# A change to a kernel

A Trainium2 kernel in Tile for eight cores. Each change is traced through the code before it is run; then its result is given, and at the end why.

## The inputs

From the reference program:

~~~python
kernel_name = 'mk_early_fusion_d1_tok_img2048_r4_7557e0'
~~~

The reference program's inputs, by name, type and shape, before any split over the cores:

~~~text
x: bfloat16 [64, 64, 64, 2]
txt: bfloat16 [64, 77, 512]
L0_tok_A: bfloat16 [64, 64, 64, 2]
L0_tok_B: bfloat16 [64, 64, 2]
L0_tok_log_dt: bfloat16 [64, 1]
L0_attn_w_qkv: bfloat16 [768, 512]
L0_attn_b_qkv: bfloat16 [768]
L0_attn_w_out: bfloat16 [512, 512]
L0_attn_b_out: bfloat16 [512]
L0_ffn_weight: bfloat16 [512, 512]
L0_ffn_bias: bfloat16 [512]
~~~

## The kernel

This version passes the check below. Parts that the changes do not touch are left out, as marked.

~~~python
from concourse import mybir
from concourse.masks import make_identity
from concourse.kernels.custom_comms.mesh import tile_mesh_alltoall_device
F32 = mybir.dt.float32
BF16 = mybir.dt.bfloat16
ALU = mybir.AluOpType
ACTF = mybir.ActivationFunctionType
AX = mybir.AxisListType
NC = 8
HL = 8
NB = 8
D = 512
ST = 64
SX = 77
S = ST + SX
NTXT = NB * SX
TXT_TILES = [(0, 128), (128, 128), (256, 128), (384, 128), (512, 104)]
GROUPS = [list(range(NC))]
def input_shard_spec():
    c = ("core_a", "core_b", "hbm")
    return {
        "x": (None, c, None, None),
        "txt": (c, None, None),
# ... lines 24 to 27 left out
def kernel(tc, ins, outs):
    nc = tc.nc
    out = outs[0][:, :, :]
    ins = {k: v[tuple([slice(None)] * len(v.shape))] for k, v in ins.items()}
    V, A, G, PE, SY = nc.vector, nc.scalar, nc.gpsimd, nc.tensor, nc.sync
    from contextlib import ExitStack
    with ExitStack() as ctx:
        ctx.enter_context(nc.allow_non_contiguous_dma(reason="small strided loads"))
        ctx.enter_context(nc.allow_low_precision(reason="bf16 operands of fp32 accumulations"))
        cst = ctx.enter_context(tc.sbuf_pool(name="cst", bufs=1))
        wk = ctx.enter_context(tc.sbuf_pool(name="wk", bufs=2))
        big = ctx.enter_context(tc.sbuf_pool(name="big", bufs=1))
        mm = ctx.enter_context(tc.psum_pool(name="mm", bufs=2))
        sh = ctx.enter_context(tc.sbuf_pool(name="sh", bufs=1))
        early = ExitStack()
        tk = early.enter_context(tc.sbuf_pool(name="tk", bufs=1))
        warm = cst.tile([128, 1], F32, name="warm")
        V.memset(warm[:], 0.0)
        A.activation(warm[:], warm[:], ACTF.Exp)
        ldt = cst.tile([128, HL], BF16, name="ldt")
        SY.dma_start(out=ldt[:], in_=ins["L0_tok_log_dt"].rearrange("h o -> o h").broadcast_to([128, HL]))
        Araw = tk.tile([128, HL, ST, 2], BF16, name="Araw")
        a_src = ins["L0_tok_A"].rearrange("h i j c -> i h j c")
        SY.dma_start(out=Araw[0:64], in_=a_src)
        SY.dma_start(out=Araw[64:128], in_=a_src)
        Braw = tk.tile([HL, ST, 2], BF16, name="Braw")
        SY.dma_start(out=Braw[:], in_=ins["L0_tok_B"])
        Craw = tk.tile([64, HL, ST, 2], BF16, name="Craw")
        A.dma_start(out=Craw[:], in_=ins["x"])
        txt = []
        tflat = ins["txt"].rearrange("b t d -> (b t) d")
        for k, (o, n) in enumerate(TXT_TILES):
            t = big.tile([128, D], BF16, name=f"txt{k}")
            SY.dma_start(out=t[:n], in_=tflat[o:o + n])
            txt.append(t)
        wq = sh.tile([128, 6, D], BF16, name="wq", offset=0)
        A.dma_start(out=wq[:], in_=ins["L0_attn_w_qkv"].rearrange("(m p) d -> p m d", p=128))
        wf = sh.tile([128, 4, D], BF16, name="wf", offset=6144)
        SY.dma_start(out=wf[:], in_=ins["L0_ffn_weight"].rearrange("(m p) d -> p m d", p=128))
        wo = sh.tile([128, 4, D], BF16, name="wo", offset=10240)
        SY.dma_start(out=wo[:], in_=ins["L0_attn_w_out"].rearrange("(m p) d -> p m d", p=128))
        bq = cst.tile([128, 6], BF16, name="bq")
        bsrc = ins["L0_attn_b_qkv"]
        for j in range(4):
            for pr in range(2):
                SY.dma_start(out=bq[32 * j:32 * j + 32, pr:4:2],
                             in_=bsrc[0:512].rearrange("(h j p r) -> j p r h", h=2, j=4, p=2)[j, pr])
        SY.dma_start(out=bq[:, 4:6], in_=bsrc[512:768].rearrange("(m p) -> p m", p=128))
        bvx = cst.tile([128, 2, 2], BF16, name="bvx")
        for j in range(4):
            for par in range(2):
                r0 = 32 * j + 16 * par
                SY.dma_start(out=bvx[r0:r0 + 16, :, 0], in_=bsrc[640:768].rearrange("(h j d) -> j d h", h=2, d=16)[j])
        brow = cst.tile([1, 2, D], BF16, name="brow")
        SY.dma_start(out=brow[:, 0, :], in_=ins["L0_attn_b_out"].unsqueeze(0))
        SY.dma_start(out=brow[:, 1, :], in_=ins["L0_ffn_bias"].unsqueeze(0))
        idb = cst.tile([128, 128], BF16, name="idb")
        make_identity(nc, idb[:])
# ... lines 86 to 89 left out
        ones1 = cst.tile([1, 128], BF16, name="ones1")
        V.memset(ones1[:], 1.0)
        with tc.psum_pool(name="tokp", bufs=1) as tp:
            dt = cst.tile([128, HL], F32, name="dt")
            A.activation(dt[:], ldt[:], ACTF.Exp)
            sgf = cst.tile([128, HL], F32, name="sgf")
            V.tensor_scalar(sgf[:], dt[:], 0.5, None, op0=ALU.mult)
# ... lines 97 to 100 left out
            for k, e in ((0, V), (1, G)):
                e.tensor_tensor(sI[k][:], idb[:].unsqueeze(1).to_broadcast([128, HL, 128]),
                                shl[:, k, :].unsqueeze(2).to_broadcast([128, HL, 128]), op=ALU.mult)
            Ab = tk.tile([128, HL, 128], BF16, name="Ab")
            V.tensor_copy(Ab[0:64, :, 0:64], Araw[0:64, :, :, 0])
            A.mul(Ab[0:64, :, 64:128], Araw[0:64, :, :, 1], -1.0)
            V.tensor_copy(Ab[64:128, :, 0:64], Araw[64:128, :, :, 1])
            A.copy(Ab[64:128, :, 64:128], Araw[64:128, :, :, 0])
# ... lines 109 to 112 left out
            def mmq(ps, pairs, start):
                n = len(pairs)
                for q in range(4):
                    for j, (l, r) in enumerate(pairs):
                        PE.matmul(ps[:, q, :], l(q), r(q), start=(start and q == 0 and j == 0),
                                  stop=(j == n - 1), skip_group_check=True)
# ... lines 119 to 122 left out
            for k in range(2):
                scaled(k, 0)
                gateA = A.copy(GTb[:, 4 * k:4 * k + 4, :], WTp[k][:])
                gate = V.tensor_copy(Gb[:, 4 * k:4 * k + 4, :], Wp[k][:])
            Bre = tk.tile([HL, 2, ST], BF16, name="Bre")
            V.tensor_copy(Bre[:], Braw[:].rearrange("h n c -> h c n"))
            bps = mm.tile([128, HL], BF16, name="bps", tag="mm")
            PE.transpose(bps[:], Bre[:].rearrange("h c n -> h (c n)"), idb[:HL, :HL])
            Bv = tk.tile([128, HL], BF16, name="Bv")
            V.tensor_copy(Bv[:], bps[:])
            Cre = tk.tile([64, HL, 2, ST], BF16, name="Cre")
            G.tensor_copy(Cre[:, :, 0, :], Craw[:, :, :, 0])
            G.tensor_scalar(Cre[:, :, 1, :], Craw[:, :, :, 1], -1.0, None, op0=ALU.mult)
            CT = tk.tile([128, HL, NC, 4, NB], BF16, name="CT")
            cps = mm.tile([128, HL, 64], BF16, name="cps", tag="mm")
            for h in range(HL):
                PE.transpose(cps[:, h, :], Cre[:, h, :, :].rearrange("p c n -> p (c n)"), idb[:64, :64])
            A.copy(CT[:, :, :, 0, :].rearrange("p h r c -> p (h r) c"),
                   cps[:].rearrange("p h (r c) -> p (h r) c", c=NB))
            def square(src, srcT, nm):
                Hb = tk.tile([128, HL, 128], BF16, name=f"{nm}b")
                HTb = tk.tile([128, HL, 128], BF16, name=f"{nm}Tb")
                for k in range(2):
                    h0 = 4 * k
                    p1 = tp.tile([128, 4, 128], F32, name="hp", tag="th", bufs=2)
                    mmq(p1, [(lambda q: srcT[:, h0 + q, :], lambda q: src[:, h0 + q, :])], True)
                    V.tensor_copy(Hb[:, h0:h0 + 4, :], p1[:])
                    p2 = tp.tile([128, 4, 128], F32, name="hp", tag="th", bufs=2)
                    mmq(p2, [(lambda q: src[:, h0 + q, :], lambda q: srcT[:, h0 + q, :])], True)
                    A.copy(HTb[:, h0:h0 + 4, :], p2[:])
                return Hb, HTb
            def times(Fb, FTb, Hb, HTb):
                for k in range(2):
                    h0 = 4 * k
                    mmq(Wp[k], [(lambda q: FTb[:, h0 + q, :], lambda q: Hb[:, h0 + q, :]),
                                (lambda q: idb[:], lambda q: Hb[:, h0 + q, :])], False)
                    mmq(WTp[k], [(lambda q: Fb[:, h0 + q, :], lambda q: HTb[:, h0 + q, :]),
                                 (lambda q: idb[:], lambda q: HTb[:, h0 + q, :])], False)
            H1, H1T = square(Gb, GTb, "H1")
            for k in range(2):
                scaled(k, 1)
            times(Gb, GTb, H1, H1T)
            H2, H2T = square(H1, H1T, "H2")
            Fb = tk.tile([128, HL, 128], BF16, name="Fb")
            FTb = tk.tile([128, HL, 128], BF16, name="FTb")
            for k in range(2):
                V.tensor_copy(Fb[:, 4 * k:4 * k + 4, :], Wp[k][:])
                A.copy(FTb[:, 4 * k:4 * k + 4, :], WTp[k][:])
            times(Fb, FTb, H2, H2T)
            Xb = tk.tile([128, HL, 128], BF16, name="Xb")
            kS = tk.tile([128, NC, 4, NB, HL], BF16, name="kS")
            def kblock(i):
                kp = tp.tile([128, HL, NC, NB], F32, name="kp", tag="th", bufs=2)
                for h in range(HL):
                    PE.matmul(kp[:, h], Xb[:, h, :], CT[:, h, :, i, :], start=h == 0, stop=True, skip_group_check=True)
                if i == 3:
                    V.tensor_copy(kS[:, 0:4, i].rearrange("p r c h -> p h r c"), kp[:, :, 0:4])
                    A.copy(kS[:, 4:8, i].rearrange("p r c h -> p h r c"), kp[:, :, 4:8])
                else:
                    (A.copy)(kS[:, :, i].rearrange("p r c h -> p h r c"), kp[:])
            for j in range(8):
                Wb = tk.tile([128, HL, 128], BF16, name="Wb", tag="Wb", bufs=2)
                WTs = tk.tile([128, HL, 128], BF16, name="WTs", tag="WTs", bufs=2)
                for k in range(2):
                    h0 = 4 * k
                    V.tensor_copy(Wb[:, h0:h0 + 4, :], Wp[k][:])
                    if j < 7:
                        A.mul(WTs[:, h0:h0 + 4, :], WTp[k][:], float(2 ** j))
                        mmq(Wp[k], [(lambda q: WTs[:, h0 + q, :], lambda q: Wb[:, h0 + q, :])], False)
                        if j < 6:
                            mmq(WTp[k], [(lambda q: Wb[:, h0 + q, :], lambda q: WTs[:, h0 + q, :])], False)
                if j == 0:
                    xp = tp.tile([128, HL], F32, name="xp0", tag="th", bufs=2)
                    for h in range(HL):
                        PE.matmul(xp[:, h:h + 1], WTs[:, h, :], Bv[:, h:h + 1], start=h == 0, stop=True, skip_group_check=True)
                    x0 = tk.tile([128, HL], F32, name="x0")
                    V.tensor_tensor(x0[:], xp[:], Bv[:], op=ALU.add)
                    V.tensor_tensor(Xb[:, :, 0], x0[:], dt[:], op=ALU.mult)
                if j < 7:
                    L = 2 ** j
                    xp = tp.tile([128, HL, L], F32, name="xp", tag="th", bufs=2)
                    for h in range(HL):
                        PE.matmul(xp[:, h, :], WTs[:, h, :], Xb[:, h, 0:L], start=h == 0, stop=True, skip_group_check=True)
                    V.scalar_tensor_tensor(Xb[:, :, L:2 * L], xp[:], 2.0, Xb[:, :, 0:L], op0=ALU.mult, op1=ALU.add)
                else:
                    kblock(0)
                    for i in range(3):
                        for k in range(2):
                            xp = tp.tile([128, 4, NC, NB], F32, name="cp", tag="th", bufs=2)
                            for q in range(4):
                                PE.matmul(xp[:, q], Wb[:, 4 * k + q, :], CT[:, 4 * k + q, :, i, :], start=q == 0, stop=True, skip_group_check=True)
                            V.scalar_tensor_tensor(CT[:, 4 * k:4 * k + 4, :, i + 1, :], xp[:], 256.0,
                                                   CT[:, 4 * k:4 * k + 4, :, i, :], op0=ALU.mult, op1=ALU.add)
                        kblock(i + 1)
        recv = tk.tile([128, NC, 4, NB, HL], BF16, name="recv")
        tile_mesh_alltoall_device(tc, recv[:].rearrange("p r i c h -> p r (i c h)"),
                                  kS[:].rearrange("p r i c h -> p r (i c h)"), replica_groups=GROUPS)
# ... lines 220 to 226 stand in the diff
            V.bn_aggr(mv[:n], st[:n])
            ve = wk.tile([128, 1], F32, name="ve", tag="ve", bufs=4)
            V.tensor_scalar(ve[:n], mv[:n, 1:2], 1e-5, None, op0=ALU.add)
            rs = wk.tile([128, 1], F32, name="rs", tag="rs", bufs=4)
# ... lines 231 to 239 stand in the diff
            ps = layernorm_T(txt[k][:n], n, V, mm.tile([128, 4, 128], BF16, name="lnps", tag="mm"))
            A.copy(xTx[:, :, o:o + n], ps[:, :, :n])
        wqT = big.tile([128, 4, 768], BF16, name="wqT")
        woT = big.tile([128, 4, D], BF16, name="woT")
        wfT = big.tile([128, 4, D], BF16, name="wfT")
        flips = [0]
        def wtrans(src, dst, nm):
            for m in range(nm):
                ps = mm.tile([128, 4, 128], BF16, name="wps", tag="mm")
                for kc in range(4):
                    PE.transpose(ps[:, kc, :], src[:, m, kc * 128:(kc + 1) * 128], idb[:])
                cp = A.copy
                if nm == 6 and m < 4:
                    for gg in range(2):
                        g = 2 * m + gg
                        d4 = dst[:, :, 0:512].rearrange("p k (h q j r) -> p k h q j r", h=2, q=2, j=4)[:, :, g // 4, :, g % 4]
                        cp(d4, ps[:, :, gg * 64:gg * 64 + 64].rearrange("p k (q r) -> p k q r", q=2))
                else:
                    cp(dst[:, :, m * 128:(m + 1) * 128], ps[:])
                flips[0] ^= 1
        wtrans(wq, wqT, 6)
        bqf = cst.tile([128, 6], F32, name="bqf")
        V.tensor_copy(bqf[:], bq[:])
        Sk = cst.tile([128, 8, 2, 16], BF16, name="Sk")
        G.tensor_copy(Sk[:], idb[:].rearrange("p (g d) -> p g d", d=16).unsqueeze(2).to_broadcast([128, 8, 2, 16]))
        pmask = cst.tile([128, 2], F32, name="pmask")
        V.tensor_reduce(pmask[:], id32[:].rearrange("p (j r d) -> p r j d", r=2, d=16), axis=AX.XY, op=ALU.add)
        rmask = cst.tile([128, 4, 2], F32, name="rmask")
        V.tensor_reduce(rmask[:], id32[:].rearrange("p (q r t) -> p q r t", r=2, t=16)[:, :, :, 0:13], axis=AX.X, op=ALU.add)
        rmb = cst.tile([128, 4, 2], BF16, name="rmb")
        V.tensor_copy(rmb[:], rmask[:])
        qT = big.tile([128, 4, NB, S], BF16, name="qT")
        kb_t = sh.tile([128, NB * ST], BF16, name="kb_t", offset=34912)
        kb_x = sh.tile([128, NTXT], BF16, name="kb_x", offset=33664)
        kzt = big.tile([128, 2, NB, 2, ST], BF16, name="kzt")
        kzx = big.tile([128, 2, NB, 2, 64], BF16, name="kzx")
        kzr = big.tile([128, 2, NB, 2, 16], BF16, name="kzr")
        G.memset(kzr[:], 0.0)
        Vt = big.tile([128, NB, 8, 2, 16], BF16, name="Vt")
        Vx = big.tile([128, NB, 8, 2, 16], BF16, name="Vx")
        Vr = big.tile([128, NB, 8, 2, 16], BF16, name="Vr")
# ... lines 281 to 310 stand in the diff
        def any_bank(nm, half):
            banks[0] += 1
# ... lines 313 to 319 stand in the diff
            for b in range(4):
                for kc in range(4):
                    for r in range(2):
                        PE.matmul(ps[64 * r:64 * r + 64, b].rearrange("p g d -> p (g d)"), lhs(kc, b0 + b), wqT[:, kc, 640:768],
                                  start=kc == 0 and b == 0, stop=kc == 3, skip_group_check=True)
            for par in range(2):
# ... lines 326 to 334 stand in the diff
        G.memset(xTr[:], 0.0)
        for r in range(2):
            G.tensor_copy(xTr[:, :, :, r, 0:13], xTx[:, :, 0:NTXT].rearrange("p k (b t) -> p k b t", t=SX)[:, :, :, 64:77])
        for s in range(2):
            ps = mm.tile([128, 8, 16], F32, name="vrp", tag="mm")
            for bqi in range(4):
                b = 4 * s + bqi
                for kc in range(4):
                    PE.matmul(ps[32 * bqi:32 * bqi + 32].rearrange("p g d -> p (g d)"),
                              xTr[:, kc, b].rearrange("p r t -> p (r t)"),
                              wqT[:, kc, 640:768], start=kc == 0, stop=kc == 3)
            vrs = wk.tile([128, 8, 16], BF16, name="vrs", tag="vrs", bufs=2)
            A.copy(vrs[:], ps[:])
            for par in range(2):
                G.tensor_tensor(Vr[:, 4 * s:4 * s + 4, :, par, :], vrs[:].unsqueeze(1).to_broadcast([128, 4, 8, 16]),
                                rmb[:, :, par].unsqueeze(2).unsqueeze(3).to_broadcast([128, 4, 8, 16]), op=ALU.mult)
        wsum = cst.tile([128, 1], F32, name="wsum")
        V.tensor_reduce(wsum[:], wf[:].rearrange("p m d -> p (m d)"), axis=AX.X, op=ALU.add, apply_absolute_value=True)
        ones32 = cst.tile([128, 128], F32, name="ones32")
        V.memset(ones32[:], 1.0)
        sps = mm.tile([128, 1], F32, name="sps", tag="mm")
        PE.matmul(sps[:], ones32[:], wsum[:], start=True, stop=True)
        scale = cst.tile([128, 1], F32, name="scale")
        V.tensor_scalar(scale[:], sps[:], 1.0 / (D * D), None, op0=ALU.mult)
        thr = cst.tile([128, 2], F32, name="thr")
        V.tensor_scalar(thr[:, 0:1], scale[:], 1e-10, 0.5, op0=ALU.add, op1=ALU.mult)
        V.tensor_scalar(thr[:, 1:2], scale[:], 1e-10, -0.5, op0=ALU.add, op1=ALU.mult)
        wneg = sh.tile([128, 4, D], BF16, name="wneg", offset=14336)
        V.tensor_scalar(wneg[:], wf[:], thr[:, 1:2], None, op0=ALU.is_lt)
        wt = sh.tile([128, 4, D], BF16, name="wt", offset=18432)
        V.tensor_scalar(wt[:], wf[:], thr[:, 0:1], None, op0=ALU.is_gt)
        for m in range(4):
            G.tensor_tensor(wt[:, m], wt[:, m], wneg[:, m], op=ALU.subtract)
        wop = sh.tile([128, 4, 2, 2, 4, 32], BF16, name="wop", offset=22528)
        for pr in range(2):
            G.tensor_copy(wop[:, :, :, pr].rearrange("p m h j r -> p (m h) j r"),
                          wo[:].rearrange("p m (h j q r) -> p (m h) q j r", h=2, j=4, q=2)[:, :, pr])
        wopv = wop[:].rearrange("p m h q j r -> p m (h q j r)")
        wtrans(wopv, woT, 4)
        wtrans(wt, wfT, 4)
        bop = mm.tile([1, D], F32, name="bop", tag="mm")
        for c in range(4):
            PE.matmul(bop[:], bvx[:, c // 2, 0:1], woT[:, c, :], start=c == 0, stop=c == 3)
        borow = cst.tile([1, D], BF16, name="borow")
        V.tensor_tensor(borow[:], bop[:], brow[:, 0, :], op=ALU.add)
        DS = cst.tile([128, 2, 128], BF16, name="DS")
        DSr = cst.tile([128, 4, 128], BF16, name="DSr")
        G.memset(DS[:], 0.0)
        G.memset(DSr[:], 0.0)
        for bb in range(2):
            for par in range(2):
                for rep in range(2):
                    o = bb * 16 + rep * 8 + par
                    G.memset(DS[par * 64:par * 64 + 64, bb, o:o + 103:34], 1.0)
                    for q in (bb, bb + 2):
                        G.tensor_copy(DSr[:, q, o:o + 103:34], rmask[:, q, par:par + 1].to_broadcast([128, 4]))
        Bsel = cst.tile([128, 4, 2, 8, 16], BF16, name="Bsel")
        for bb in range(2):
            G.tensor_copy(Bsel[:, :, bb], idb[:].rearrange("p (c b e m) -> p c b e m", b=2, e=2, m=8)[:, :, bb, 0].unsqueeze(3).to_broadcast([128, 4, 8, 16]))
        gated.close()
        pp = ctx.enter_context(tc.psum_pool(name="pp", bufs=1, reuse_waits="tile"))
        xTt = sh.tile([128, 4, NB * ST], BF16, name="xTt", offset=35936)
# ... lines 397 to 426 stand in the diff
                PE.matmul(o, kz[r, c // 2, b].rearrange("p r t -> p (r t)"), qT[r, c, b, :], start=i == 0, stop=True, skip_group_check=True)
            return f
        def rem_region(s, c):
            def f(j, o, i):
                r = slice(32 * j, 32 * j + 32)
                for bqi in range(4):
                    b = 4 * s + bqi
                    PE.matmul(o[32 * bqi:32 * bqi + 32], kzr[r, c // 2, b].rearrange("p r t -> p (r t)"), qT[r, c, b, :],
                              start=i == 0, stop=True, skip_group_check=True)
            return f
        sends = []
        def post(t, m, is_tok):
            if is_tok:
                n = 128
                cols = lambda c: aT[:, c, 2 * m:2 * m + 2].rearrange("p b s -> p (b s)")
# ... lines 442 to 539 stand in the diff
~~~

## The check

Each version is built for the chip and then run in the instruction-level simulator with its race detector on. The run must end, and the outputs must be finite and agree with the reference within bounds. A version can fail by a data race, a semaphore race, a deadlock, NaN or inf, wrong values, a read of memory that it has not written, or a refusal by the build. The simulator fills memory that was never written with NaN and refuses most reads of bytes that still belong to an earlier tile. Tile gives a tile its slot at its first write; tiles of one tag take their slots in the order in which the code first writes them, while other ready work may be reordered; a deadlock over slots is found when the kernel is built.

## Change 1, to the kernel above

~~~diff
--- before.py
+++ after.py
@@ -220,7 +220,7 @@
         gated = ExitStack()
         gated.enter_context(tc.issue_after(gate.ins))
         gated.enter_context(tc.issue_after(gateA.ins))
-        def layernorm_T(src, n, eng, ps, dst_tag="xn"):
+        def normalise(src, n, eng):
             st = wk.tile([128, 6], F32, name="st", tag="st", bufs=4)
             V.bn_stats(st[:n], src)
             mv = wk.tile([128, 2], F32, name="mv", tag="mv", bufs=4)
@@ -231,9 +231,13 @@
             G.tensor_tensor(rs[:n], ve[:n], nhalf[:n], op=ALU.pow)
             xn = wk.tile([128, D], BF16, name="xn", tag="xn", bufs=3)
             eng.tensor_scalar(xn[:n], src, mv[:n, 0:1], rs[:n], op0=ALU.subtract, op1=ALU.mult)
+            return xn
+        def transposed(xn, n, ps):
             for kc in range(4):
                 PE.transpose(ps[:, kc, :n], xn[:n, kc * 128:(kc + 1) * 128], idb[:n, :n])
             return ps
+        def layernorm_T(src, n, eng, ps):
+            return transposed(normalise(src, n, eng), n, ps)
         xTx = sh.tile([128, 4, NTXT + 8], BF16, name="xTx", offset=26624)
         G.memset(xTx[:, :, NTXT:], 0.0)
         for k, (o, n) in enumerate(TXT_TILES):
@@ -281,30 +285,37 @@
         G.memset(Vt[:], 0.0)
         G.memset(Vx[:], 0.0)
         def qkv(xT, segs, q_out, kb, kz_out, bank, qeng):
-            for (o, n, b0, nbt) in segs:
-                for c in range(4):
-                    ps = bank("qps")
-                    for kc in range(4):
-                        PE.matmul(ps[:, :n], wqT[:, kc, c * 128:(c + 1) * 128], xT(kc, o, n), start=kc == 0, stop=kc == 3)
-                    t = n // nbt
-                    if qeng[c] == "A":
-                        A.activation(q_out(c, b0, nbt), ps[:, :n].rearrange("p (b t) -> p b t", t=t), ACTF.Identity, bias=bqf[:, c:c + 1])
-                    else:
-                        V.tensor_scalar(q_out(c, b0, nbt), ps[:, :n].rearrange("p (b t) -> p b t", t=t), bqf[:, c:c + 1], None, op0=ALU.add)
+            def q_unit(o, n, b0, nbt, c):
+                ps = bank("qps")
+                for kc in range(4):
+                    PE.matmul(ps[:, :n], wqT[:, kc, c * 128:(c + 1) * 128], xT(kc, o, n), start=kc == 0, stop=kc == 3)
+                src = ps[:, :n].rearrange("p (b t) -> p b t", t=n // nbt)
+                if qeng[c] == "A":
+                    A.activation(q_out(c, b0, nbt), src, ACTF.Identity, bias=bqf[:, c:c + 1])
+                else:
+                    V.tensor_scalar(q_out(c, b0, nbt), src, bqf[:, c:c + 1], None, op0=ALU.add)
+            def k_unit(o, n, b0, nbt):
                 ps = bank("kps")
                 for kc in range(4):
                     PE.matmul(ps[:, :n], wqT[:, kc, 512:640], xT(kc, o, n), start=kc == 0, stop=kc == 3)
                 V.tensor_scalar(kb[:, o:o + n], ps[:, :n], bqf[:, 4:5], None, op0=ALU.add)
-                for c in range(2):
-                    ps = bank("kxp")
-                    PE.matmul(ps[:, :n], Sk[:, 4 * c:4 * c + 4].rearrange("p g r d -> p (g r d)"), kb[:, o:o + n], start=True, stop=True)
-                    t = n // nbt
-                    pv = ps[:, :n].rearrange("p (b t) -> p b t", t=t)
-                    A.activation(kz_out(c, b0, nbt, 0), pv[:, :, 0:64], ACTF.Copy, scale=pmask[:, 0:1])
-                    V.tensor_scalar(kz_out(c, b0, nbt, 1), pv[:, :, 0:64], pmask[:, 1:2], None, op0=ALU.mult)
-                    if t > 64:
-                        for par in range(2):
-                            V.tensor_scalar(kzr[:, c, b0:b0 + nbt, par, 0:13], pv[:, :, 64:77], pmask[:, par:par + 1], None, op0=ALU.mult)
+            def z_unit(o, n, b0, nbt, c):
+                ps = bank("kxp")
+                PE.matmul(ps[:, :n], Sk[:, 4 * c:4 * c + 4].rearrange("p g r d -> p (g r d)"), kb[:, o:o + n], start=True, stop=True)
+                t = n // nbt
+                pv = ps[:, :n].rearrange("p (b t) -> p b t", t=t)
+                A.activation(kz_out(c, b0, nbt, 0), pv[:, :, 0:64], ACTF.Copy, scale=pmask[:, 0:1])
+                V.tensor_scalar(kz_out(c, b0, nbt, 1), pv[:, :, 0:64], pmask[:, 1:2], None, op0=ALU.mult)
+                if t > 64:
+                    for par in range(2):
+                        V.tensor_scalar(kzr[:, c, b0:b0 + nbt, par, 0:13], pv[:, :, 64:77], pmask[:, par:par + 1], None, op0=ALU.mult)
+            units = []
+            for g in segs:
+                units.append(lambda g=g: k_unit(*g))
+                units += [lambda g=g, c=c: q_unit(*g, c) for c in range(2)]
+                units += [lambda g=g, c=c: z_unit(*g, c) for c in range(2)]
+                units += [lambda g=g, c=c: q_unit(*g, c) for c in range(2, 4)]
+            return units
         def mm_bank(nm):
             return mm.tile([128, 512], F32, name=nm, tag="mm")
         banks = [0]
@@ -313,7 +324,7 @@
             if banks[0] % 2 == 0:
                 return mm_bank(nm)
             if half == 0:
-                return pp.tile([128, 512], F32, name=nm, tag="sc", bufs=3)
+                return pp.tile([128, 512], F32, name=nm, tag="sc", bufs=4)
             return pp.tile([128, 512], F32, name=nm, tag="av", bufs=2)
         def vproj(lhs, Vout, b0):
             ps = mm.tile([128, 4, 8, 16], F32, name="vps", tag="mm")
@@ -326,9 +337,10 @@
                 r = slice(par * 64, par * 64 + 64)
                 (A.copy if par else V.tensor_copy)(Vout[r, b0:b0 + 4, :, par, :].rearrange("p b g d -> p (b g) d"),
                                                    ps[r].rearrange("p b g d -> p (b g) d"))
-        qkv(lambda kc, o, n: xTx[:, kc, o:o + n], [(0, 308, 0, 4), (308, 308, 4, 4)],
+        for u in qkv(lambda kc, o, n: xTx[:, kc, o:o + n], [(0, 308, 0, 4), (308, 308, 4, 4)],
             lambda c, b0, n: qT[:, c, b0:b0 + n, ST:S], kb_x,
-            lambda c, b0, n, par: kzx[:, c, b0:b0 + n, par, :], mm_bank, "AAAA")
+            lambda c, b0, n, par: kzx[:, c, b0:b0 + n, par, :], mm_bank, "AAAA"):
+            u()
         for b0 in (0, 4):
             vproj(lambda kc, b: xTx[:, kc, b * SX:b * SX + 64], Vx, b0)
         xTr = sh.tile([128, 4, NB, 2, 16], BF16, name="xTr", offset=31616)
@@ -397,30 +409,29 @@
         rec2 = big.tile([128, 4, NB, NC, HL], BF16, name="rec2")
         for c in range(NB):
             (V.tensor_copy, G.tensor_copy, V.tensor_copy, A.copy)[c % 4](rec2[:, :, c], recv[:, :, :, c, :].rearrange("p r i h -> p i r h"))
-        def tok_half(half):
-            for m in (2 * half, 2 * half + 1):
-                ps = pp.tile([128, 4, 128], BF16, name="rps", tag="ln", bufs=1)
-                for i in range(4):
-                    PE.transpose(ps[:, i, :], rec2[:, i, 2 * m:2 * m + 2].rearrange("p c r h -> p (c r h)"), idb[:])
-                ps2 = layernorm_T(ps[:].rearrange("p i l -> p (i l)"), 128, V, pp.tile([128, 4, 128], BF16, name="lnps", tag="av", bufs=2))
-                (V.tensor_copy if m % 2 else A.copy)(xTt[:, :, m * 128:(m + 1) * 128], ps2[:])
-            qkv(lambda kc, o, n: xTt[:, kc, o:o + n], [(256 * half, 256, 4 * half, 4)],
-                lambda c, b0, n: qT[:, c, b0:b0 + n, 0:ST], kb_t,
-                lambda c, b0, n, par: kzt[:, c, b0:b0 + n, par, :], lambda nm: any_bank(nm, half), "AVAV" if half == 0 else "VVVV")
-            vproj(lambda kc, b: xTt[:, kc, b * ST:b * ST + 64], Vt, 4 * half)
+        for m in range(4):
+            ps = pp.tile([128, 4, 128], BF16, name="rps", tag="sc", bufs=4)
+            for i in range(4):
+                PE.transpose(ps[:, i, :], rec2[:, i, 2 * m:2 * m + 2].rearrange("p c r h -> p (c r h)"), idb[:])
+            ps2 = layernorm_T(ps[:].rearrange("p i l -> p (i l)"), 128, V, pp.tile([128, 4, 128], BF16, name="lnps", tag="av", bufs=2))
+            (V.tensor_copy if m % 2 else A.copy)(xTt[:, :, m * 128:(m + 1) * 128], ps2[:])
+        def tok_qkv(half):
+            units = qkv(lambda kc, o, n: xTt[:, kc, o:o + n], [(256 * half, 256, 4 * half, 4)],
+                        lambda c, b0, n: qT[:, c, b0:b0 + n, 0:ST], kb_t,
+                        lambda c, b0, n, par: kzt[:, c, b0:b0 + n, par, :], lambda nm: any_bank(nm, half), "VAVA" if half == 0 else "VVVV")
+            units.append(lambda: vproj(lambda kc, b: xTt[:, kc, b * ST:b * ST + 64], Vt, 4 * half))
+            return units
         early.close()
         at = ctx.enter_context(tc.sbuf_pool(name="at", bufs=1, reuse_waits="tile"))
         aT = big.tile([128, 4, NB, ST], BF16, name="aT")
         exr = at.tile([128, 2, 4, 4, S], BF16, name="exr")
         every = [sh.tile([128, NC, D], BF16, name=f"ev{t}", offset=8192 * (t % 5)) for t in range(9)]
-        def scores(regions, jj, dsts):
+        def scores(regions, j, dst):
             n = len(regions)
-            sc = [pp.tile([128, 512], F32, name="sc", tag="sc", bufs=3) for _ in dsts]
+            sc = pp.tile([128, 512], F32, name="sc", tag="sc", bufs=4)
             for i, f in enumerate(regions):
-                for k in range(len(dsts)):
-                    f(jj + k, sc[k][:, i * S:(i + 1) * S], i)
-            for k, dst in enumerate(dsts):
-                A.activation(dst, sc[k][:, 0:n * S].rearrange("p (n s) -> p n s", s=S), ACTF.Exp, scale=0.25)
+                f(j, sc[:, i * S:(i + 1) * S], i)
+            A.activation(dst, sc[:, 0:n * S].rearrange("p (n s) -> p n s", s=S), ACTF.Exp, scale=0.25)
         def main_region(kz, b, c):
             def f(j, o, i):
                 r = slice(32 * j, 32 * j + 32)
@@ -442,98 +453,140 @@
             else:
                 o, n = TXT_TILES[m]
                 cols = lambda c: aTx[:, c, o:o + n]
-            ps = mm.tile([128, D], F32, name="ops", tag="mm")
-            PE.matmul(ps[:n], ones1[:, :n], borow[:], start=True, stop=False, skip_group_check=True)
-            if is_tok:
-                for i in range(4):
-                    PE.matmul(ps[:, i * 128:(i + 1) * 128], rec2[:, i, 2 * m:2 * m + 2].rearrange("p c r h -> p (c r h)"), idb[:],
-                              start=False, stop=False, skip_group_check=True)
-            else:
-                PE.matmul(ps[:n], idb[:n, :n], txt[m][:n], start=False, stop=False, skip_group_check=True)
-            for c in range(4):
-                PE.matmul(ps[:n], cols(c), woT[:, c, :], start=False, stop=c == 3, skip_group_check=True)
-            ps2 = layernorm_T(ps[:n], n, V, pp.tile([128, 4, 128], BF16, name="lnps", tag="ln", bufs=1))
-            yT = wk.tile([128, 4, 128], BF16, name="yT", tag="yT", bufs=3)
-            V.tensor_scalar(yT[:, :, :n], ps2[:, :, :n], scale[:], None, op0=ALU.mult)
-            PE.matmul(ps[:n], ones1[:, :n], brow[:, 1, :], start=False, stop=False, skip_group_check=True)
-            for c in range(4):
-                PE.matmul(ps[:n], yT[:, c, :n], wfT[:, c, :], start=False, stop=c == 3, skip_group_check=True)
-            o_t = wk.tile([128, D], BF16, name="o_t", tag="o_t", bufs=5)
-            A.copy(o_t[:n], ps[:n])
-            ev = every[t]
-            with tc.collective(replica_groups=GROUPS, shared_outs=[ev[:]], sems=1) as cc:
-                (rs,) = cc.sems
-                inc = cc.remote_dma_broadcast_einops(ev[:n], o_t[:n], remote_sem=rs, repeat="R p f -> S p R f")
-                cc.wait_inc(rs, inc, acquire=[ev[:]])
-            if is_tok:
-                for c2 in range(2):
-                    dst = out.rearrange("(r b) s d -> b s r d", r=NC)[2 * m + c2, 0:ST]
-                    SY.dma_start(out=dst, in_=ev[64 * c2:64 * c2 + 64])
-            else:
-                f = o
-                while f < o + n:
-                    b = f // SX
-                    e = min(o + n, (b + 1) * SX)
-                    dst = out.rearrange("(r b) s d -> b s r d", r=NC)[b, ST + f - b * SX:ST + e - b * SX]
-                    SY.dma_start(out=dst, in_=ev[f - o:e - o])
-                    f = e
+            st = {}
+            def proj_a():
+                ps = st["ps"] = mm.tile([128, D], F32, name="ops", tag="mm")
+                PE.matmul(ps[:n], ones1[:, :n], borow[:], start=True, stop=False, skip_group_check=True)
+                if is_tok:
+                    for i in range(4):
+                        PE.matmul(ps[:, i * 128:(i + 1) * 128], rec2[:, i, 2 * m:2 * m + 2].rearrange("p c r h -> p (c r h)"), idb[:],
+                                  start=False, stop=False, skip_group_check=True)
+                else:
+                    PE.matmul(ps[:n], idb[:n, :n], txt[m][:n], start=False, stop=False, skip_group_check=True)
+            def proj_b(cs):
+                ps = st["ps"]
+                for c in cs:
+                    PE.matmul(ps[:n], cols(c), woT[:, c, :], start=False, stop=c == 3, skip_group_check=True)
+                if cs[-1] == 3:
+                    st["xn"] = normalise(ps[:n], n, V)
+            def turn():
+                ps2 = transposed(st["xn"], n, pp.tile([128, 4, 128], BF16, name="lnps", tag="av", bufs=2))
+                yT = st["yT"] = wk.tile([128, 4, 128], BF16, name="yT", tag="yT", bufs=3)
+                V.tensor_scalar(yT[:, :, :n], ps2[:, :, :n], scale[:], None, op0=ALU.mult)
+            def ffn(cs):
+                ps, yT = st["ps"], st["yT"]
+                if cs[0] == 0:
+                    PE.matmul(ps[:n], ones1[:, :n], brow[:, 1, :], start=False, stop=False, skip_group_check=True)
+                for c in cs:
+                    PE.matmul(ps[:n], yT[:, c, :n], wfT[:, c, :], start=False, stop=c == 3, skip_group_check=True)
+                if cs[-1] == 3:
+                    send()
+            def send():
+                o_t = wk.tile([128, D], BF16, name="o_t", tag="o_t", bufs=5)
+                V.tensor_copy(o_t[:n], st["ps"][:n])
+                ev = every[t]
+                with tc.collective(replica_groups=GROUPS, shared_outs=[ev[:]], sems=1) as cc:
+                    (rs,) = cc.sems
+                    inc = cc.remote_dma_broadcast_einops(ev[:n], o_t[:n], remote_sem=rs, repeat="R p f -> S p R f")
+                    cc.wait_inc(rs, inc, acquire=[ev[:]])
+                if is_tok:
+                    for c2 in range(2):
+                        dst = out.rearrange("(r b) s d -> b s r d", r=NC)[2 * m + c2, 0:ST]
+                        SY.dma_start(out=dst, in_=ev[64 * c2:64 * c2 + 64])
+                else:
+                    f = o
+                    while f < o + n:
+                        b = f // SX
+                        e = min(o + n, (b + 1) * SX)
+                        dst = out.rearrange("(r b) s d -> b s r d", r=NC)[b, ST + f - b * SX:ST + e - b * SX]
+                        SY.dma_start(out=dst, in_=ev[f - o:e - o])
+                        f = e
+            return ([proj_a, lambda: proj_b((0, 1)), lambda: proj_b((2, 3))], [turn], [lambda: ffn((0, 1)), lambda: ffn((2, 3))])
         aTx = big.tile([128, 4, NTXT], BF16, name="aTx")
         plan = [[(True, 0), (False, 0)], [(True, 1), (False, 1)], [(True, 2), (False, 2)], [(True, 3), (False, 3), (False, 4)]]
         exd = {}
         def pair_scores(bp):
-            if bp % 2 == 0:
-                s = bp // 2
-                for jj in (0, 2):
-                    for c0 in (0, 2):
-                        scores([rem_region(s, c) for c in (c0, c0 + 1)], jj, [exr[:, s, c0:c0 + 2, j, :] for j in (jj, jj + 1)])
+            units = []
             for b in (2 * bp, 2 * bp + 1):
                 ex = exd[b] = at.tile([128, 8, 4, S], BF16, name="ex", tag="ex", bufs=4)
                 regs = [main_region(kz, b, c) for kz in (kzx, kzt) for c in range(4)]
                 for i0 in (0, 3, 6):
                     i1 = min(8, i0 + 3)
-                    for jj in (0, 2):
-                        scores(regs[i0:i1], jj, [ex[:, i0:i1, j, :] for j in (jj, jj + 1)])
+                    units += [lambda r=regs[i0:i1], j=j, d=ex[:, i0:i1, j, :]: scores(r, j, d) for j in range(4)]
+                if b % 4 == 0:
+                    s = b // 4
+                    units += [lambda c0=c0, j=j: scores([rem_region(s, c) for c in (c0, c0 + 1)], j, exr[:, s, c0:c0 + 2, j, :])
+                              for c0 in (0, 2) for j in range(4)]
+            return units
         def pair_out(bp):
             bs = (2 * bp, 2 * bp + 1)
-            den = pp.tile([128, S], F32, name="den", tag="av", bufs=2)
+            st = {}
             terms = []
             for bb, b in enumerate(bs):
                 for j in range(4):
                     terms += [(DS[:, bb, 32 * j:32 * j + 32], lambda c, b=b, j=j, tl=tl: exd[b][:, tl * 4 + c, j, :]) for tl in range(2)]
                     terms.append((DSr[:, b % 4, 32 * j:32 * j + 32], lambda c, b=b, j=j: exr[:, b // 4, c, j, :]))
-            for k, (w, x) in enumerate(terms):
-                for c in range(4):
-                    PE.matmul(den[32 * c:32 * c + 32], w, x(c), start=k == 0, stop=k == len(terms) - 1, skip_group_check=True)
-            rcp = wk.tile([128, S], BF16, name="rcp", tag="rcp", bufs=2)
-            V.reciprocal(rcp[:], den[:])
-            for bb, b in enumerate(bs):
-                s = b // 4
-                for cp in range(2):
-                    num = pp.tile([128, 2, S], F32, name="num", tag="av", bufs=2)
-                    for c2 in range(2):
-                        c = 2 * cp + c2
-                        for tl, Vb in enumerate((Vx, Vt, Vr)):
-                            for j in range(4):
-                                x = exr[:, s, c, j, :] if tl == 2 else exd[b][:, tl * 4 + c, j, :]
-                                PE.matmul(num[32 * j:32 * j + 32, c2, :], Vb[:, b, 4 * (c // 2) + j].rearrange("p r d -> p (r d)"), x,
-                                          start=tl == 0, stop=tl == 2, skip_group_check=True)
-                    nb_ = wk.tile([128, 2, S], BF16, name="nb_", tag="nb_", bufs=4)
-                    (V.tensor_copy if cp else A.copy)(nb_[:], num[:])
-                    rb = pp.tile([128, 2, S], F32, name="rb", tag="av", bufs=2)
-                    for c2 in range(2):
-                        c = 2 * cp + c2
-                        PE.matmul(rb[:, c2, :], Bsel[:, c, bb].rearrange("p m d -> p (m d)"), rcp[:],
-                                  start=True, stop=True, skip_group_check=True)
-                    V.tensor_tensor(aT[:, 2 * cp:2 * cp + 2, b, :], rb[:, :, 0:ST], nb_[:, :, 0:ST], op=ALU.mult)
-                    V.tensor_tensor(aTx[:, 2 * cp:2 * cp + 2, b * SX:(b + 1) * SX], rb[:, :, ST:S], nb_[:, :, ST:S], op=ALU.mult)
-        tok_half(0)
-        pair_scores(0)
-        tok_half(1)
-        slot = 0
-        for bp in range(4):
-            if bp < 3:
-                pair_scores(bp + 1)
-            pair_out(bp)
-            for (is_tok, m) in plan[bp]:
-                post(slot, m, is_tok)
-                slot += 1
+            def den(k0, k1):
+                if k0 == 0:
+                    st["den"] = pp.tile([128, S], F32, name="den", tag="av", bufs=2)
+                d = st["den"]
+                for k in range(k0, k1):
+                    w, x = terms[k]
+                    for c in range(4):
+                        PE.matmul(d[32 * c:32 * c + 32], w, x(c), start=k == 0, stop=k == len(terms) - 1, skip_group_check=True)
+                if k1 == len(terms):
+                    rcp = st["rcp"] = wk.tile([128, S], BF16, name="rcp", tag="rcp", bufs=2)
+                    V.reciprocal(rcp[:], d[:])
+            def num(b, cp):
+                num = pp.tile([128, 2, S], F32, name="num", tag="av", bufs=2)
+                for c2 in range(2):
+                    c = 2 * cp + c2
+                    for tl, Vb in enumerate((Vx, Vt, Vr)):
+                        for j in range(4):
+                            x = exr[:, b // 4, c, j, :] if tl == 2 else exd[b][:, tl * 4 + c, j, :]
+                            PE.matmul(num[32 * j:32 * j + 32, c2, :], Vb[:, b, 4 * (c // 2) + j].rearrange("p r d -> p (r d)"), x,
+                                      start=tl == 0, stop=tl == 2, skip_group_check=True)
+                nb_ = st[b, cp] = wk.tile([128, 2, S], BF16, name="nb_", tag="nb_", bufs=4)
+                V.tensor_copy(nb_[:], num[:])
+            def norm(b, cp):
+                rb = pp.tile([128, 2, S], F32, name="rb", tag="av", bufs=2)
+                for c2 in range(2):
+                    PE.matmul(rb[:, c2, :], Bsel[:, 2 * cp + c2, b % 2].rearrange("p m d -> p (m d)"), st["rcp"][:],
+                              start=True, stop=True, skip_group_check=True)
+                nb_ = st[b, cp]
+                V.tensor_tensor(aT[:, 2 * cp:2 * cp + 2, b, :], rb[:, :, 0:ST], nb_[:, :, 0:ST], op=ALU.mult)
+                V.tensor_tensor(aTx[:, 2 * cp:2 * cp + 2, b * SX:(b + 1) * SX], rb[:, :, ST:S], nb_[:, :, ST:S], op=ALU.mult)
+            units = [lambda k=k: den(k, k + 4) for k in range(0, 24, 4)]
+            todo = [(b, cp) for b in bs for cp in range(2)]
+            units += [lambda: num(*todo[0])]
+            for i in range(4):
+                if i < 3:
+                    units.append(lambda i=i: num(*todo[i + 1]))
+                units.append(lambda i=i: norm(*todo[i]))
+            return units
+        def merge(a, b):
+            na, nb = len(a), len(b)
+            seq = sorted([((i + 0.5) / na, 0, i) for i in range(na)] + [((i + 0.5) / nb, 1, i) for i in range(nb)])
+            return [(a, b)[w][i] for _, w, i in seq]
+        def run(units):
+            for u in units:
+                u()
+        with tc.manual_schedule(engines={mybir.EngineType.PE}):
+            run(tok_qkv(0))
+            run(merge(pair_scores(0), tok_qkv(1)))
+            late = []
+            slot = 0
+            for bp in range(4):
+                posts = []
+                for (is_tok, m) in plan[bp]:
+                    posts.append(post(slot, m, is_tok))
+                    slot += 1
+                if bp == 3:
+                    pa, pb, pc = posts
+                    run(merge(pair_out(bp), late) + pa[0] + pb[0] + pa[1] + pa[2] + pc[0] + pb[1] + pb[2] + pc[1] + pc[2])
+                    break
+                firsts = [u for p3 in posts for u in p3[0]]
+                seq = merge(pair_out(bp), late)
+                late = [u for p3 in posts for u in p3[1]] + [u for p3 in posts for u in p3[2]]
+                seq += firsts
+                run(merge(pair_scores(bp + 1), seq))
~~~

### Trace

1. The hunks in order.
 - `layernorm_T` splits into `normalise` (wk tags st, mv, ve, rs, xn) and `transposed` (PE into a given PSUM tile).
 - `qkv` now returns closures in the order k, q0, q1, z0, z1, q2, q3.
 - Tag `sc` goes from 3 to 4 buffers. Tag `ln` goes away.
 - The text call runs its units at once.
 - `tok_half` splits: a loop over m fills `xTt` with `rps` in tag `sc`; `tok_qkv` returns units.
 - `scores` takes one j and one dst.
 - `post` returns three lists: `proj_a`/`proj_b`, `turn`, `ffn` (which calls `send`). Its `lnps` moves to tag `av`, and `o_t` is copied by V.
 - `pair_scores` and `pair_out` return units; `merge` interleaves them; the PE order is fixed by `tc.manual_schedule(engines={mybir.EngineType.PE})`.

2. PSUM total. Pool `mm` has 2 banks. In `pp`, `sc` is 4 and `av` is 2. `kps` and the other [128, 512] F32 tiles are 2 KiB, exactly one bank; `rps` and `lnps` in bf16 are 1 KiB, padded to one. The sum is 8 banks, and the Trainium skill (PSUM) gives 8 per partition. Before, it was 2 + 3 + 2 + 1 = 8. It fits.

3. Closures. Could a late-bound name hit the wrong value? In `qkv`, `g=g, c=c` are bound. In `pair_scores`, r, j, d, c0 are bound, but `s` is free. It is set only under `if b % 4 == 0`, which is b=0 for bp=0 and b=4 for bp=2, once per call, so s=0 and s=1 hold. In `terms`, b, j, tl are bound and `DS[:, bb, ...]` is evaluated at once. `norm` uses `b % 2`; bs starts even, so it equals the old bb. `half`, `o`, `n`, `cols`, `t` are locals of their own call. `st` in `post` is a new dict per call, and the `st` tile inside `normalise` is another scope.

4. Coverage of `den`. Terms: 2 b × 4 j × 3 = 24, and `range(0, 24, 4)` gives six units. k=0 starts each of the quadrants 32c; k=23 stops, and `k1 == len(terms)` fires the reciprocal in the sixth. Between the units other PE work runs. Could it clear these bits? A start clears only its own bank, and live tiles do not share one. The sum survives.

5. `num` keeps `start=tl == 0` per quadrant. The c2=1 start clears the bits of c2=0 only after that group is complete. `scores` writes regions i=0..2 at columns 0, 141, 282 with start only at i=0; 423 columns fit 512, and the later regions find clear bits and overwrite. The values are right.

6. Who writes before whom? `tok_qkv(0)` runs first: k_unit writes `kb_t` before the z_units read it, and `xTt` for all four m is written by the loop above. `pair_scores(0)` reads b=0,1 and the remainder of b=0..3, all in half 0. The remainder of s=1 is in `pair_scores(2)`, merged with `pair_out(1)`, after `tok_qkv(1)`. `exr[:, 1]` is read first in `pair_out(2)`. `firsts` of bp is appended after the whole of `pair_out(bp)`, and merging keeps relative order. Text tile 1 (rows 128–255) needs b≤3, done at bp=1; tile 2 (to 383) needs b≤4 at bp=2; tiles 3 and 4 come at bp=3. Every read follows its writer.

7. `ex` has 4 buffers. Trip bp=0 writes b=2,3 in `pair_scores(1)` while `pair_out(0)` reads 0,1. Trip bp=1 writes 4,5 over the slots of 0,1, whose readers lie in the previous run. Closed.

8. Slots of `mm` under a fixed PE order. `ops` lives from `proj_a` to the copy in `send`. After bp=0, two are live, which fills `mm`. Does any other PE unit need `mm` before they go? In bp=1, `seq` is `pair_out(1)` merged with late (turn0, turn1, ffn0a, ffn0b, ffn1a, ffn1b), then the new firsts. Scores use `sc`, outputs use `av`, and `any_bank` and `vproj` finished with `tok_qkv(1)`. The ffns come before the next `proj_a`. At bp=3 the order is pa[0], pb[0], pa[1], pa[2], pc[0]: pa is freed before pc asks. No cycle.

9. Slots of `av`. Merging 14 units of `pair_out` with 6 late ones: den positions .036, .107, .179, .25, .321, .393; turns .083, .25. Order: den0, turn0, den1, den2, den3, turn1, den4, den5. So `den` holds one slot across two `lnps`. Does turn1 wait on den, whose end is behind it on PE? turn0's tile is released once V writes `yT`, which needs no later PE work, and slots come from a free pool, so turn1 takes that one. Fixed rotation would close a cycle, but nothing printed says rotation. Then num0, num1, norm0 and so on are each freed by one V instruction; norm0 waits for `rcp` and `nb_`, both from earlier PE units.

10. The wk tags: two `xn` are live between trips, and at bp=3 at most two before pc's; 3 buffers suffice. `yT` has two of 3. `nb_` has at most two waiting of 4. `rcp` one at a time of 2. `o_t` follows the sends, with 5.

11. `ops` read in the middle of its group: `normalise` on V reads `ps`, and `ffn` writes the same bank. `ffn` comes after `turn`, which needs `xn`, and the bank dependency is tracked as well, so V and PE do not meet there. The accumulation keeps its bits, since the flags of ffn are start=False and V writes none.

12. Sends: called in slot order 0..8 on every core (turns first, then ffn0, ffn1; at the end pa, pb, pc). `ev4` at 32768 to 40960 covers `kb_x`, `kb_t` and `xTt`, whose readers finish in `tok_qkv`; `ev5` reuses offset 0 as before. The `shared_outs` handshake is unchanged. The G pow in `normalise` needs no later PE unit of its own core, so waits across cores stay ordered. Legality: V reads PSUM and writes `o_t` in SBUF, one PSUM input; no G instruction gains a PSUM operand.

13. `early.close()` still follows the rec2 copies, and the new loop reads only `rec2`, which is in `big`.

14. Weighing: no wrong index, unwritten read or bank clash was found. The riskiest new access is turn1's `lnps` in `av` while `den` is open under fixed PE order; it is closed by the release of turn0's tile after `V.tensor_scalar(yT[:, :, :n], ps2[:, :, :n], ...)`. Were it to fail, a slot deadlock at the build would be first. The forecast is a pass.

Verdict before the run: it passes the check (chance of passing: 77 in 100).

### Result

The version passed the check.

## Why change 1 passed

A near version deadlocked:

~~~text
concourse.bass_interp.DeadlockException: Deadlock detected!
Tile ops_3208 (needed by I-3209, InstMatmult from kernel.py::459) is waiting for a slot of tag 'mm' of pool 'mm' (bufs=2); all of that tag's slots are held by ops_3171, ops_3191.
If the tiles on a line above must be live at the same time, raise bufs= for their tag or give some of them another tag.
Core 0, ins I-3210, InstMatmult from kernel.py::465 deadlocked waiting for instruction I-3209, InstMatmult from kernel.py::459 to start in instruction I-3210
Core 0, ins I-3211, InstMatmult from kernel.py::469 deadlocked waiting for instruction I-3210, InstMatmult from kernel.py::465 to start in instruction I-3211
[cut]
~~~

From that version to this one:

~~~diff
--- before.py
+++ after.py
@@ -582,8 +582,11 @@
                     posts.append(post(slot, m, is_tok))
                     slot += 1
+                if bp == 3:
+                    pa, pb, pc = posts
+                    run(merge(pair_out(bp), late) + pa[0] + pb[0] + pa[1] + pa[2] + pc[0] + pb[1] + pb[2] + pc[1] + pc[2])
+                    break
                 firsts = [u for p3 in posts for u in p3[0]]
                 seq = merge(pair_out(bp), late)
                 late = [u for p3 in posts for u in p3[1]] + [u for p3 in posts for u in p3[2]]
                 seq += firsts
-                run(merge(pair_scores(bp + 1), seq) if bp < 3 else seq)
-            run(late)
+                run(merge(pair_scores(bp + 1), seq))
~~~

The place where it could most easily have broken is the tail, at `bp == 3`. `plan[3]` holds three posts, and `manual_schedule` fixes PE order. Each `proj_a` takes an `ops` tile from tag `mm`, which has two buffers. That tile is last read by `V.tensor_copy(o_t[:n], st["ps"][:n])` in `send`, which runs from the last `ffn` unit.

The near version appended all of `firsts` to `seq` and ran `late` only after it. So three `proj_a` units preceded any `send` of those posts. The message says that `ops_3208` waits for a slot of `mm` while `ops_3171` and `ops_3191` hold both. Only this trip has a third post, and I-3210, next on PE, comes from kernel.py::465, the text branch of `proj_a`. So the holders are the tiles of `(True, 3)` and `(False, 3)`, and the waiter is that of `(False, 4)`. The units that would free them stand behind I-3209 on PE, so the wait cannot end.

This version runs `pa[0] + pb[0] + pa[1] + pa[2] + pc[0]`. `pa[2]` ends in `send`, so one `ops` tile is free before `pc[0]` asks, and at most two are live. Earlier trips have two posts each, and their `late` units are merged into the next trip's `pair_out` ahead of that trip's `firsts`. The rule, that a live tile keeps its slot, comes from the message.

On a chip. No chip run of this version is shown, and a pass in the simulator leaves that open.

The trace in hindsight. The forecast was right. Step 8 decided it: it followed `ops` from `proj_a` to the copy in `send`, and found `pa` freed before `pc` asks.

Step 9 is false in "each freed by one V instruction": `rb` in `norm` is read by two, the `V.tensor_tensor` into `aT` and the one into `aTx`. Both follow only earlier PE units, so no cycle arises.

Step 12 is false for `kb_x` in "whose readers finish in `tok_qkv`": `kb_x` is read by the units of the text `qkv` call, which run before `tok_qkv`.

Step 13 is false as worded in "reads only `rec2`": the loop's transposes also read `idb`, which is in `cst` and which `early.close()` does not touch.

Step 14 ranked tag `av` as the riskiest; the near version broke on `mm`. Step 9's open doubt, fixed rotation of the two `av` slots, is settled by the pass, since by its own account rotation would have closed a cycle.

To carry over. When a change fixes PE order by hand and splits work into units, count for each tag the tiles live at every first write, the last trip with its extra post included, and check that the unit which frees a slot precedes the unit that asks for it.
